# A change to a kernel

A Trainium2 kernel in raw Bass. Each change is traced through the code before it is run; then its result is given, and at the end why.

## The inputs

The reference program's inputs, by name, type and shape:

~~~text
x: float32 [4, 512, 512]
ctx_1024: float32 [4, 512, 256]
g_xattn: float32 [4]
g_ffn: float32 [4]
L0_xattn_in_proj_w: float32 [512, 256]
L0_xattn_conv_w: float32 [512, 1, 4]
L0_xattn_conv_b: float32 [512]
L0_xattn_x_proj_w: float32 [48, 512]
L0_xattn_dt_proj_w: float32 [512, 16]
L0_xattn_dt_proj_b: float32 [512]
L0_xattn_A_log: float32 [512, 16]
L0_xattn_D: float32 [512]
L0_ffn_w_gate: float32 [512, 2048]
L0_ffn_w_up: float32 [512, 2048]
L0_ffn_w_down: float32 [2048, 512]
L1_xattn_Wq: float32 [128, 256]
L1_xattn_bq: float32 [128]
L1_xattn_Wk: float32 [128, 256]
L1_xattn_bk: float32 [128]
L1_ffn_gate_w: float32 [1408, 512]
L1_ffn_up_w: float32 [1408, 512]
L1_ffn_down_w: float32 [512, 1408]
L1_ffn_gate_s: float32 [1408]
L1_ffn_up_s: float32 [1408]
L1_ffn_down_s: float32 [512]
L2_xattn_in_proj_w: float32 [512, 256]
L2_xattn_conv_w: float32 [512, 4]
L2_xattn_conv_b: float32 [512]
L2_xattn_x_proj_w: float32 [48, 512]
L2_xattn_dt_proj_w: float32 [512, 16]
L2_xattn_dt_proj_b: float32 [512]
L2_xattn_A_log: float32 [512, 16]
L2_xattn_D: float32 [512]
L2_ffn_gate_w: float32 [512, 1536]
L2_ffn_up_w: float32 [512, 1536]
L2_ffn_down_w: float32 [1536, 512]
L2_ffn_gate_scale: float32 [1536]
L2_ffn_up_scale: float32 [1536]
L2_ffn_down_scale: float32 [512]
L3_xattn_Wq: float32 [512, 2048]
L3_xattn_Wk: float32 [256, 2048]
L3_xattn_Wv: float32 [256, 2048]
L3_xattn_Wo: float32 [2048, 512]
L3_xattn_gq: float32 [128]
L3_xattn_gk: float32 [128]
L3_ffn_w1: float32 [2048, 512]
L3_ffn_b1: float32 [2048]
L3_ffn_gamma: float32 [2048]
L3_ffn_beta: float32 [2048]
L3_ffn_w2: float32 [512, 2048]
L3_ffn_b2: float32 [512]
~~~

## The kernel

This version passes the check below. Parts that the changes do not touch are left out, as marked.

~~~python
from contextlib import ExitStack
import numpy as np
import concourse.bass as bass
from concourse import mybir
P = 128
B, S, D = 4, 512, 512
CD = 256
NT = S // P
NK = D // P
CK = CD // P
EPS = 1e-5
F32 = mybir.dt.float32
BF16 = mybir.dt.bfloat16
I32 = mybir.dt.int32
ALU = mybir.AluOpType
ACT = mybir.ActivationFunctionType
AX = mybir.AxisListType
DI, DS, DC, DR = 512, 16, 4, 16
XP = DR + 2 * DS
# ... lines 20 to 26 stand in the diff
def kv_slot(n, last):
    i = n - (DS - KV_HEADS)
    return i if 0 <= i < (KV_HEADS - KV_LEAD if last else KV_HEADS) else None
def mamba_tiles(last):
    names = []
    for n in range(DS):
        names += [("h", n, t) for t in range(4)]
        if kv_slot(n, last) is not None:
            names += [("kv", kv_slot(n, last), half) for half in range(2)]
        if n == 0:
            names += [("in", 1, e) for e in range(NE)]
        if n == 2 and not last:
            names += [("in", 0, e) for e in range(NE)]
        if n == 3:
            names += [("x", 1)]
        if n in (4, 5):
            names += [("dt", 1, 2 * (n - 4) + e) for e in range(2)]
        if n == 8 and not last:
            names += [("x", 0)]
        if n in (9, 10) and not last:
            names += [("dt", 0, 2 * (n - 9) + e) for e in range(2)]
        if n == 14:
            names += [("z", t) for t in range(4)]
        if n == 15 and not last:
            names += [("c", 0), ("c", 1)]
    return {name: i for i, name in enumerate(names)}
FIRST_TILES = {name: i for i, name in enumerate(
    [("in", 0, e) for e in range(NE)] + [("kv", i, half) for i in range(2) for half in range(2)]
    + [("x", 0), ("c", 0), ("c", 1)] + [("dt", 0, e) for e in range(NE)]
    + [("kv", i, half) for i in range(2, KV_LEAD) for half in range(2)])}
BATCH_TILES, LAST_TILES = mamba_tiles(False), mamba_tiles(True)
assert len(BATCH_TILES) % 4 == 0
GROUPS = {0: (4, 4, 4, 4), 1: (3, 3, 3, 2), 2: (3, 3, 3, 3)}
TILES = {s: sum(g) for s, g in GROUPS.items()}
TILE_COLS = 3 * D
EARLY = 8
SLOT = 4 * TILE_COLS
H, HD = 16, 128
HEAD_Q, HEAD_KV = NK * HD, CK * 2 * HD
F3 = 2048
NF = F3 // P
BIT_CHUNK = 2 * NK * F3 // B
BIT_PIECE = BIT_CHUNK // H
BIT_W = 23600 - NK * F3 // 2
RND = 1.5 * 2.0**23
STAGES = 8
def small_layout():
    at, n = {}, 0
    for m in (0, 1):
        for name, w in (("cw", NE * DC), ("cb", NE), ("dtb", NE), ("alog", NE * DS), ("dd", NE)):
            at[name, m] = (n, w)
            n += w
    for s in (1, 2):
        for name in ("gs", "us"):
            at[name, s] = (n, TILES[s])
            n += TILES[s]
    for name in ("bq", "bk", "gq", "gk"):
        at[name] = (n, 1)
        n += 1
    return at, n
SMALL, NSMALL = small_layout()
ROWS = {"g": (0, 8), "ds1": (8, D), "ds2": (8 + D, D), "b2": (8 + 2 * D, D), "b1": (8 + 3 * D, F3),
        "gamma": (8 + 3 * D + F3, F3), "beta": (8 + 3 * D + 2 * F3, F3)}
NROWS = 8 + 3 * D + 3 * F3
def flamingo(nc, x_d, ctx_d, small_d, rows_d, min_d, mdt_d, ffn_d, qk_d, head_d, wo_d, bit_d, out_d, stages=STAGES):
    with ExitStack() as stack:
        def sb(name, cols, dt=F32, parts=P):
            return stack.enter_context(nc.sbuf_tensor(name, [parts, cols], dt))
        def sem(name):
            return stack.enter_context(nc.semaphore(name))
        xres = sb("xres", B * NT * D)
        ln = sb("ln", NT * D)
        lnT = sb("lnT", NK * S)
        ctx = sb("ctx", CK * S)
        ident = sb("ident", P)
        small = sb("small", NSMALL)
        gates = sb("gates", 16)
        stat = sb("stat", 160)
        idle = sb("idle", 1)
        ones = sb("ones", P)
# ... lines 107 to 116 left out
        acc_stash = nc.dram_tensor("acc_stash", (P, NE * S), F32, kind="Internal").ap()
# ... lines 118 to 141 left out
        (m_h0, m_h1, m_delta, m_du, m_dA0, m_dA1, m_hT, m_zT, m_bcs, m_xd, m_cT, m_pad, m_diag, m_kctx, m_kv0, m_kv1) = split(
# ... lines 143 to 148 left out
        m_acc = (xres[:, (B - 1) * NT * D:B * NT * D], m_nd)
        m_bc = [m_bcs[:, i * S:(i + 1) * S] for i in range(NBC)]
        hT3, zT3, cT3 = t3(m_hT, NT), t3(m_zT, NT), t3(m_cT, NT)
# ... lines 152 to 203 left out
        tile_filled, tile_taken = sem("tile_filled"), sem("tile_taken")
# ... lines 205 to 219 left out
        acc_added, acc_loaded = sem("acc_added"), sem("acc_loaded")
# ... lines 221 to 316 left out
        def _(sp):
# ... lines 318 to 334 left out
            def mamba(stage):
# ... lines 336 to 342 left out
                def body(b, last):
# ... lines 344 to 347 left out
                    for n in range(DS):
# ... lines 349 to 361 left out
                        if n == ACC_LOAD:
                            sp.wait_ge(acc_added, b * (len(ACC) * 16) + len(ACC) * 16)
                            sp.dma_start(m_acc[last], acc_stash).then_inc(acc_loaded, 16)
# ... lines 365 to 446 left out
                    if i % 2 == 0 and i // 2 + 2 < B:
                        load_ctx(i // 2 + 2, a_qk, i + 4)
                    sp.wait_ge(r_rounded, i + 1)
                    sp.dma_start(w_stash[:, i * PIECE // 2:(i + 1) * PIECE // 2], r_out[i % 2]).then_inc(r_stored[i % 2], 16)
                    if i + 2 < EARLY:
                        load_raw(i + 2)
            def attention3(stage):
                def load_queries(h, count):
                    sp.wait_ge(h_qp, count)
                    sp.dma_start(h_w[h % 2], head_d[h * P:(h + 1) * P, 0:HEAD_Q]).then_inc(h_wloaded[h % 2], 16)
                def body(b, last):
                    for h in range(H):
                        sp.wait_ge(h_pv, b * H + max(h - 1, 0))
                        sp.dma_start(h_kv[h % 2], kv_stashed(b, h)).then_inc(h_kv_loaded[h % 2], 16)
                        if h + 2 < H or not last:
                            load_queries((h + 2) % H, b * H + (h + 1))
                        if h >= 2:
                            sp.wait_ge(b_wq_ready, b * H + (h - 1))
                        else:
                            sp.wait_ge(b_wq_ready, b * H)
                        sp.dma_start(h_bit[h % 2], bit_d[:, bass.ds(b * BIT_CHUNK + h * BIT_PIECE, BIT_PIECE)]
                                     ).then_inc(b_wloaded[h % 2], 16)
                sp.wait_ge(x_done, B * stage)
                for parity in range(2):
                    sp.wait_ge(kv_stored[parity], B * KV_HEADS * 16)
                for i in range(3):
                    sp.wait_ge(gk_stored[i], GK_STORES[i] * 16)
                for h in range(2):
                    sp.dma_start(h_w[h], head_d[h * P:(h + 1) * P, 0:HEAD_Q]).then_inc(h_wloaded[h], 16)
                sp.dma_start(wo3, wo_d.rearrange("(h p) n -> p h n", p=P)).then_inc(h_wo_loaded, 16)
                batches(sp, body)
            def bitnet(stage):
                sp.wait_ge(h_out_ready, B * H)
                for buf, name, arrived in ((b_b1, "b1", b_b1_loaded), (b_gamma, "gamma", b_rloaded),
                                           (b_beta, "beta", b_rloaded), (b_b2, "b2", b_rloaded)):
                    at, n = ROWS[name]
                    sp.dma_start(buf, rows_d[:, at:at + n].partition_broadcast(P)).then_inc(arrived, 16)
            plan = [lambda: mamba(0), lambda: (ffn(1, 0), load_constants()), lambda: attention1(2), lambda: ffn(3, 1),
                    lambda: gate_mamba(4), lambda: ffn8(5), lambda: attention3(6), lambda: bitnet(7)]
            for run in plan[:stages]:
                run()
            for b in range(B):
                if stages == 8:
                    sp.wait_ge(b_done, NT * (b + 1))
                else:
                    sp.wait_ge(x_done, B * (stages - 1) + b + 1)
                sp.dma_start(out_d[b * S:(b + 1) * S, :].rearrange("(t p) d -> p t d", p=P),
                             t3(xres[:, b * NT * D:(b + 1) * NT * D], NT)).then_inc(out_stored, 16)
            sp.wait_ge(out_stored, 16 * B)
        @block.gpsimd
        def _(pool):
            nc.gpsimd.memset(ident[:, :], 0.0).then_inc(ident_ready, 1)
            pool.wait_ge(ident_ready, 1)
            nc.gpsimd.affine_select(out=ident[:, :], in_=ident[:, :], compare_op=ALU.not_equal, fill=1.0, base=0,
                                    pattern=[[-1, P]], channel_multiplier=1).then_inc(ident_ready, 1)
            nc.gpsimd.memset(ones[:, :], 1.0).then_inc(ident_ready, 1)
            pool.wait_ge(ident_ready, 2)
            nc.gpsimd.tensor_copy(identb_, ident[:, :]).then_inc(ident_ready, 1)
            nc.gpsimd.memset(idle[:, :], 0.0).then_inc(ident_ready, 1)
            pool.wait_ge(ident_ready, 5)
            def wait(sem, value, count):
                pool.wait_ge(sem, value)
                pool.wait_ge(zeros_added, count)
                nc.gpsimd.tensor_tensor(idle[:, :], idle[:, :], idle[:, :], ALU.add).then_inc(zeros_added, 1)
            KV_FIRST, KV_WAITS = 2 * KV_LEAD, 2 * KV_HEADS + len(ACC)
            KV_ALL = KV_WAITS * B
            def store_unit(place, index, count, next_head, i):
                for half in range(2):
                    wait(tile_taken, index[half] + 1, count + half)
                    pool.dma_start(place[:, half * 4 * HD:(half + 1) * 4 * HD], m_kv[half]).then_inc(kv_stored[half], 16)
                if next_head is not None:
                    pool.dma_start(m_kvw[i % 2], head_d[next_head * P:(next_head + 1) * P, HEAD_Q:]
                                   ).then_inc(kvw_loaded[i % 2], 16)
            def store_kv(b, last):
                tile = batch_tiles(b, last)
                slots = KV_HEADS - KV_LEAD if last else KV_HEADS
                count = b * KV_WAITS + KV_FIRST
                for n in range(DS):
                    if n in ACC:
                        if n > ACC[0]:
                            pool.wait_ge(acc_added, b * (len(ACC) * 16) + ACC.index(n) * 16)
                        wait(tile_taken, tile("h", n, NT - 1)[0] + 1, count)
                        count += 1
                        pool.dma_start(acc_stash, m_acc[last], accum_op=ALU.add if n > ACC[0] else ALU.bypass
                                       ).then_inc(acc_added, 16)
                    i = kv_slot(n, last)
                    if i is not None:
                        h = (KV_LEAD + i) % KV_HEADS
                        place = kv_stashed(b + (1 if i >= KV_HEADS - KV_LEAD else 0), h)
                        store_unit(place, [tile("kv", i, half)[0] for half in range(2)], count,
                                   None if last and i + 2 >= slots else (h + 2) % KV_HEADS, i)
                        count += 2
            def store_late(k):
                b, h = k // LATE, KV_HEADS + k % LATE
                wait(gk_taken, 2 * k + 2, KV_ALL + 2 * (B * (4 + 2 * STATES) - 2) + k)
                pool.dma_start(kv_stashed(b, h), g_kv[k % 3]).then_inc(gk_stored[k % 3], 16)
            def feed_states(stage, s):
                pool.wait_ge(x_done, B * stage)
                if s == 0:
                    pool.wait_ge(stash_stored, B * 48)
                    pool.wait_ge(bc_stored[1], B * 16)
                else:
                    pool.wait_ge(s_y_stored, B * 16)
                WAITS = 4 + 2 * STATES
                pool.dma_start(s_delta, stashed(0, 0)).then_inc(s_delta_loaded, 16)
                pool.dma_start(s_du, stashed(1, 0)).then_inc(s_du_loaded, 16)
                def body(b, last):
                    before = b * WAITS + (s * (B * WAITS - 2) + KV_ALL)
                    wait(s_y_stored, b * 16 + s * B * 16, before)
                    pool.dma_start(s_y, stashed(2, b)).then_inc(s_y_loaded, 16)
                    for j in range(STATES):
                        n = s * STATES + j
                        wait(s_dBu_ready, state(s, b, j), before + (1 + 2 * j))
                        pool.dma_start(s_B, bc_row(1, b, n)).then_inc(s_B_loaded, 16)
                        wait(s_hC_ready, state(s, b, j), before + (2 + 2 * j))
                        pool.dma_start(s_C, bc_row(1, b, DS + n)).then_inc(s_C_loaded, 16)
                    at = before + (1 + 2 * STATES)
                    if not last:
                        wait(s_dA_ready, state(s, b, STATES), at)
                        pool.dma_start(s_delta, stashed(0, b + 1)).then_inc(s_delta_loaded, 16)
                        wait(s_dBu_ready, state(s, b, STATES), at + 1)
                        pool.dma_start(s_du, stashed(1, b + 1)).then_inc(s_du_loaded, 16)
                    wait(s_y_added, state(s, b, STATES), at + (0 if last else 2))
                    pool.dma_start(stashed(2, b), s_y).then_inc(s_y_stored, 16)
                batches(pool, body)
            for i in range(KV_LEAD):
                store_unit(kv_stashed(0, i), [first_tiles("kv", i, half)[0] for half in range(2)], 2 * i,
                           (i + 2) % KV_HEADS, i)
            batches(pool, store_kv)
            for half in range(2):
                pool.wait_ge(kv_stored[half], B * KV_HEADS * 16)
            if stages > 1:
                feed_states(1, 0)
            if stages > 3:
                feed_states(3, 1)
                for k in range(B * LATE):
                    store_late(k)
            if stages > 1:
                pool.wait_ge(s_y_stored, B * 16 * (2 if stages > 3 else 1))
            if stages > 3:
                for i in range(3):
                    pool.wait_ge(gk_stored[i], GK_STORES[i] * 16)
        @block.scalar
        def _(act):
            chain = Chain(act, act_chain)
            act.wait_ge(small_loaded, 32)
            nc.scalar.activation(gates[:, 8:16], gates[:, 0:8], ACT.Tanh).then_inc(gates_ready, 1)
            for m in range(2):
                nc.scalar.activation(const(("alog", m)), const(("alog", m)), ACT.Exp).then_inc(gates_ready, 1)
            act.wait_ge(consts_ready, 1)
            def take_lnT(stage, b):
                for k in range(NK):
                    act.wait_ge(tr_done, (b + B * LNT[stage]) * NK + (k + 1))
                    last = nc.scalar.activation(lnT3[:, k, :], ps[:, 4 + k, :], ACT.Copy)
                last.then_inc(lnT_ready, 1)
            def state_decay(s, b, j):
                if j == 0:
                    act.wait_ge(s_delta_loaded, b * 16 + (s * B * 16 + 16))
                act.wait_ge(s_scan_done, state(s, b, j))
                n = s * STATES + j
                for e in range(NE):
                    last = nc.scalar.activation(t3(s_dA, NE)[:, e, 1:], t3(s_delta, NE)[:, e, 1:], ACT.Exp,
                                                scale=t3(const(("alog", 1)), NE)[:, e, n:n + 1])
                last.then_inc(s_dA_ready, 1)
            def mamba(stage):
                alog = t3(const(("alog", 0)), NE)
                delta3, e3 = t3(m_delta, NE), t3(m_e, NE)
# ... lines 614 to 666 left out
                def body(b, last):
                    front_b, front_a = 2 * b + 1, 2 * b + 2
                    tile = batch_tiles(b, last)
                    for n in range(DS):
# ... lines 671 to 714 left out
                        turned = t3(m_acc[last] if n in ACC and n % 2 else m_hT, NT)
                        sent = sum(m in ACC for m in range(n - 1))
                        if n - 2 in ACC and (n in ACC or n % 2 == 0):
                            act.wait_ge(acc_added, b * (len(ACC) * 16) + sent * 16)
# ... lines 719 to 923 left out
        def _(pe):
# ... lines 925 to 930 left out
                    last.then_inc(tr_done, 1)
            def product(out, parts, more=None):
                for i, (lhsT, rhs) in enumerate(parts):
                    last = nc.tensor.matmul(out, lhsT, rhs, start=(i == 0), stop=(i == len(parts) - 1))
                return last
            def mamba(stage):
                u3, diag3 = t3(m_u, NE), t3(m_diag, NE)
                def free(i):
                    if not (isinstance(i, int) and i < 4):
                        pe.wait_ge(tile_taken, i - 3)
                def inproj(m, ctx_count, tile):
                    pe.wait_ge(ctx_loaded, ctx_count * 16)
                    for e in range(NE):
                        i, bank = tile("in", m, e)
                        free(i)
                        product(ps[:, bank, :], [(win[m][:, c, e * P:(e + 1) * P], ctx3[:, c, :]) for c in range(CK)]
                                ).then_inc(tile_filled, 1)
                def xproj(f, m, tile):
                    w3 = t3(m_next[m][0], NE)
                    i, bank = tile("x", m)
                    free(i)
                    pe.wait_ge(u_ready, f + 1)
                    product(ps[0:XP, bank, :], [(wxp[m][:, e, :], w3[:, e, :]) for e in range(NE)]).then_inc(tile_filled, 1)
                def turn_c(tile):
                    for half in range(2):
                        i, bank = tile("c", half)
                        for j in range(2):
                            t = 2 * half + j
                            mm = nc.tensor.transpose(ps[:, bank, j * XP:(j + 1) * XP], m_xd[0:XP, t * P:(t + 1) * P],
                                                     ident[0:XP, 0:XP])
                        mm.then_inc(tile_filled, 1)
                def keys_values(slot, ctx_count, weights, tile):
                    w = t3(m_kvw[slot % 2], CK)
                    pe.wait_ge(kctx_loaded, ctx_count * 16)
                    if isinstance(weights, int) and weights == 0:
                        pe.wait_ge(kvw_first, 32)
                    else:
                        pe.wait_ge(kvw_loaded[slot % 2], weights * 16)
                    for half in range(2):
                        i, bank = tile("kv", slot, half)
                        free(i)
                        for j in range(2):
                            t = 2 * half + j
                            mm = product(ps[:, bank, j * 256:(j + 1) * 256],
                                         [(kctx3[:, c, t * P:(t + 1) * P], w[:, c, :]) for c in range(CK)])
                        mm.then_inc(tile_filled, 1)
                def dt(m, half, tile):
                    pe.wait_ge(tile_taken, tile("x", m)[0] + 1)
                    for e in (2 * half, 2 * half + 1):
                        i, bank = tile("dt", m, e)
                        free(i)
                        product(ps[:, bank, :], [(wdt[m][:, e * P:(e + 1) * P], m_xd[0:DR, :])]).then_inc(tile_filled, 1)
                def body(b, last):
                    tile = batch_tiles(b, last)
                    for n in range(DS):
                        h3 = t3(m_h[n % 2], NE)
                        pe.wait_ge(scan_done, b * DS + (n + 1))
                        for t in range(NT):
                            i, bank = tile("h", n, t)
                            free(i)
                            for e in range(NE):
                                mm = nc.tensor.transpose(ps[:, bank, e * P:(e + 1) * P], h3[:, e, t * P:(t + 1) * P], ident[:, :])
                            mm.then_inc(tile_filled, 1)
                        slot = kv_slot(n, last)
                        if slot is not None:
                            keys_values(slot, b + (2 if slot >= KV_HEADS - KV_LEAD else 1),
                                        b * (KV_HEADS // 2) + (KV_LEAD + slot) // 2, tile)
                        if n == 0:
                            pe.wait_ge(y_ready, b)
                        if n == ACC_AT:
                            pe.wait_ge(acc_loaded, b * 16 + 16)
                            for t in range(NT):
                                mm = nc.tensor.matmul(ps[:, t, :], ident[:, :], t3(m_acc[last], NT)[:, t, :], start=False, stop=False)
                            mm.then_inc(nsum_done, 1)
                        if n not in ACC:
                            for t in range(NT):
                                pe.wait_ge(tile_taken, tile("h", n, t)[0] + 1)
                                mm = nc.tensor.matmul(ps[:, t, :], ident[:, :], hT3[:, t, :], start=(n == 0), stop=(n == DS - 1))
                            mm.then_inc(nsum_done, 1)
                        if n == 0:
# ... lines 1011 to 1017 stand in the diff
                        if n == 2 and not last:
                            inproj(0, b + 2, tile)
                        if n == 3:
                            xproj(2 * b + 1, 1, tile)
                        if n in (4, 5):
                            dt(1, n - 4, tile)
                        if n == 8 and not last:
                            xproj(2 * b + 2, 0, tile)
                        if n in (9, 10) and not last:
                            dt(0, n - 9, tile)
                        if n == 14:
                            pe.wait_ge(ln_ready, b + (B * stage + 1))
                            for k in range(NT):
                                i, bank = tile("z", k)
                                free(i)
                                for t in range(NT):
                                    mm = nc.tensor.transpose(ps[:, bank, t * P:(t + 1) * P], ln3[:, t, k * P:(k + 1) * P], ident[:, :])
                                mm.then_inc(tile_filled, 1)
                        if n == 15 and not last:
                            turn_c(tile)
                pe.wait_ge(mw_loaded[0], 32)
                inproj(0, 1, first_tiles)
                for i in range(2):
                    keys_values(i, 1, i // 2, first_tiles)
                xproj(0, 0, first_tiles)
                pe.wait_ge(tile_taken, first_tiles("c", 1)[0] - 3)
                pe.wait_ge(tile_taken, first_tiles("x", 0)[0] + 1)
                turn_c(first_tiles)
                dt(0, 0, first_tiles)
                dt(0, 1, first_tiles)
                for i in range(2, KV_LEAD):
                    keys_values(i, 1, i // 2, first_tiles)
                pe.wait_ge(diag_ready, 1)
                batches(pe, body)
                pe.wait_ge(tile_taken, batch_tiles(B - 1, True)("h", DS - 1, NT - 1)[0] + 1)
            def gate_mamba(stage):
                w4 = g_kvw.rearrange("p (i c n) -> p i c n", i=LATE, c=CK)
                def units(first, last):
                    for k in range(first, last):
                        b, i = divmod(k, LATE)
                        if i == 0:
                            pe.wait_ge(gk_loaded[b % 2], b // 2 * 16 + 16)
                        if k >= 2:
                            pe.wait_ge(gk_taken, 2 * k - 2)
                        for half in range(2):
                            for j in range(2):
                                t = 2 * half + j
                                mm = product(ps[:, 4 + 2 * (k % 2) + half, j * 256:(j + 1) * 256],
                                             [(g_kctx[b % 2][:, c, t * P:(t + 1) * P], w4[:, i, c, :]) for c in range(CK)])
                            mm.then_inc(gk_filled, 1)
                def gate(b):
                    y3 = t3(g_y[b % 2], NE)
                    pe.wait_ge(g_y_ready, b + 1)
                    pe.wait_ge(x_done, B * stage + b)
                    for t in range(NT):
                        for e in range(NE):
                            mm = nc.tensor.transpose(ps[:, t, e * P:(e + 1) * P], y3[:, e, t * P:(t + 1) * P], ident[:, :])
                        mm.then_inc(g_tr, 1)
                pe.wait_ge(sg_ready, TILE_BASE[2])
                pe.wait_ge(h_ready, TILE_BASE[2])
                pe.wait_ge(gkw_loaded, LATE * 16)
                units(0, 3)
                gate(0)
                units(3, 6)
                gate(1)
                units(6, 10)
                gate(2)
                units(10, 13)
                pe.wait_ge(gk_taken, 26)
                transpose_ln(stage + 1, 0)
                gate(3)
                pe.wait_ge(lnT_ready, B * LNT[stage + 1] + 1)
                units(13, B * LATE)
            def ffn(stage, s):
                T = TILES[s]
                if s:
                    pe.wait_ge(x_done, B * stage)
                transpose_ln(stage, 0)
                def body(b, last):
                    first = [0]
# ... lines 1098 to 1351 left out
        def _(dve):
# ... lines 1353 to 1363 left out
            def rsqrt(out, a, n, tmp):
# ... lines 1365 to 1367 left out
                link(v.tensor_scalar(out.bitcast(I32), out.bitcast(I32), -1.0, float(0x5F3759DF), ALU.mult, ALU.add))
                for _ in range(3):
                    link(v.tensor_tensor(sq, out, out, ALU.mult))
                    link(v.tensor_tensor(sq, sq, half, ALU.mult))
                    link(v.scalar_tensor_tensor(out=out, in0=sq, scalar=1.5, in1=out, op0=ALU.add, op1=ALU.mult))
            def layernorm(stage, b):
# ... lines 1374 to 1381 left out
                link(v.tensor_scalar(var, mv.rearrange("p (t c) -> p t c", c=2)[:, :, 1], EPS, None, ALU.add))
# ... lines 1383 to 1392 left out
            def add_x(stage, b, t, product):
                return v.scalar_tensor_tensor(out=x_tile(b, t), in0=product, scalar=tg(stage), in1=x_tile(b, t),
                                              op0=ALU.mult, op1=ALU.add)
            def state_step(s, b, i):
# ... lines 1397 to 1406 left out
                elif k == 1:
                    dve.wait_ge(s_dA_ready, before + 1)
                    dve.wait_ge(s_dBu_ready, before + 1)
                    v.tensor_tensor_scan(s_h, s_dA, s_h, 0.0, ALU.mult, ALU.add).then_inc(s_scan_done, 1)
# ... lines 1411 to 1414 left out
                else:
# ... lines 1416 to 1418 left out
                    v.tensor_tensor(s_y, s_y, s_h, ALU.add).then_inc(s_y_added, 1)
            def mamba(stage):
                def convolve(f, m, tile):
                    cw, conv3 = t3(const(("cw", m)), NE), t3(m_next[m][0], NE)
                    for j in range(DC - 1, -1, -1):
                        for e in range(NE):
# ... lines 1425 to 1427 left out
                            else:
                                ins = v.scalar_tensor_tensor(out=conv3[:, e, :], in0=pad3[:, e, j:j + S],
                                                             scalar=cw[:, e, j:j + 1], in1=conv3[:, e, :],
                                                             op0=ALU.mult, op1=ALU.add)
# ... lines 1432 to 1434 left out
                def softplus(f, m):
                    nd = m_next[m][1]
                    dve.wait_ge(sp_exp, f + 1)
                    link(v.tensor_scalar(m_w, m_e, 1.0, None, ALU.add))
# ... lines 1439 to 1442 left out
                def take_next(f, b):
                    dve.wait_ge(sp_ln, f + 1)
                    dve.wait_ge(sp_corrected, f + 1)
                    v.tensor_tensor(m_delta, m_nd, m_w, ALU.add).then_inc(delta_ready, 1)
                def state_of(b, n):
# ... lines 1448 to 1452 left out
                    v.tensor_tensor_scan(h, m_dA[n % 2], h, 0.0, ALU.mult, ALU.add).then_inc(scan_done, 1)
                def body(b, last):
                    front_b, front_a = 2 * b + 1, 2 * b + 2
                    tile = batch_tiles(b, last)
                    for n in range(1, DS):
# ... lines 1458 to 1474 left out
                        if n == 10:
                            dve.wait_ge(sp_ln, front_b + 1)
                            dve.wait_ge(sp_corrected, front_b + 1)
                            link(v.tensor_tensor(m_nd2, m_nd2, m_w, ALU.add))
# ... lines 1479 to 1499 left out
                    v.scalar_tensor_tensor(out=x, in0=m_zT, scalar=tg(stage), in1=x, op0=ALU.mult, op1=ALU.add
# ... lines 1501 to 1532 left out
            def top2(raw, out):
# ... lines 1534 to 1538 left out
                v.tensor_tensor(sm[:, 0, :], c[:, 0, :], c[:, 1, :], ALU.add)
                v.tensor_tensor(sm[:, 1, :], c[:, 3, :], c[:, 4, :], ALU.add)
                v.tensor_tensor(sm[:, 2, :], c[:, 1, :], c[:, 3, :], ALU.add)
                link(v.tensor_tensor(sm[:, 3, :], c[:, 2, :], c[:, 4, :], ALU.add))
                v.tensor_tensor(sm[:, 0, :], sm[:, 0, :], c[:, 2, :], ALU.add)
                v.tensor_tensor(sm[:, 1, :], sm[:, 1, :], c[:, 0, :], ALU.subtract)
                v.tensor_tensor(sm[:, 2, :], sm[:, 2, :], c[:, 5, :], ALU.subtract)
                link(v.tensor_tensor(sm[:, 3, :], sm[:, 3, :], c[:, 5, :], ALU.add))
# ... lines 1547 to 1550 left out
            def round_fp8(out, w, tmp):
                link(v.tensor_scalar(tmp.bitcast(I32), w.bitcast(I32), 0x7F800000, None, ALU.bitwise_and))
                link(v.tensor_scalar(tmp, tmp, 2.0**-6, 1.5 * 2.0**20, ALU.max, ALU.mult))
                link(v.tensor_tensor(w, w, tmp, ALU.add))
# ... lines 1555 to 1560 left out
            def ffn(stage, s):
# ... lines 1562 to 1569 left out
                def body(b, last):
# ... lines 1571 to 1600 left out
                    for t in range(NT):
# ... lines 1602 to 1604 left out
                        else:
                            tmp = t3(f_tmp, NT)[:, t, :]
                            link(v.tensor_tensor(tmp, ps[:, t, :], f_ds, ALU.mult))
                            ins = v.tensor_tensor(x_tile(b, t), x_tile(b, t), tmp, ALU.add)
# ... lines 1609 to 1615 left out
            def ffn8(stage):
# ... lines 1617 to 1629 left out
                def sum_abs(c):
                    dve.wait_ge(b_abs_loaded, c * 16 + 16)
                    v.tensor_reduce(stat[:, bass.ds(c + 120, 1)], e_bit, AX.X, ALU.add, apply_absolute_value=True
                                    ).then_inc(b_wabs, 1)
                def body(b, first, last):
# ... lines 1635 to 1660 left out
                    for t in range(NT):
                        dve.wait_ge(ffn_done, (b + B * 2) * NT + (t + 1))
                        link(v.tensor_tensor(e_out, ps[:, t, :], e_ds, ALU.mult))
                        ins = v.tensor_tensor(x_tile(b, t), x_tile(b, t), e_out, ALU.add)
# ... lines 1665 to 1722 left out
            def bit_front(c):
# ... lines 1724 to 1732 left out
                link(v.tensor_scalar(var, mv.rearrange("p (t c) -> p t c", c=2)[:, :, 1], EPS, None, ALU.add))
# ... lines 1734 to 1739 left out
                dq1, diag3 = dq1s[c % 2], b_diag3[c % 2]
# ... lines 1741 to 1744 left out
                for t in range(NT):
                    v.tensor_scalar(diag3[:, t, :], ident[:, :], inv[:, t:t + 1], None, ALU.mult)
                    last = v.tensor_scalar(nx3[:, t, :], nx3[:, t, :], sc[:, t:t + 1], RND, ALU.mult, ALU.add)
# ... lines 1748 to 1752 left out
            def attention3(stage):
# ... lines 1754 to 1759 left out
                def take_sums(b, h):
                    dve.wait_ge(h_qss, b * H + (h + 1))
                    v.tensor_scalar(qsums, ps[:, 1, 0:NT], HD * EPS, None, ALU.add).then_inc(h_qss_used, 1)
                def normalize(b, h):
# ... lines 1764 to 1766 left out
                    link(v.tensor_reduce(ksums, ksq, AX.X, ALU.add))
                    link(v.tensor_scalar(ksums, ksums, 1.0 / HD, EPS, ALU.mult, ALU.add))
# ... lines 1769 to 1772 left out
                def bit_scales():
                    dve.wait_ge(b_sum, 1)
                    link(v.tensor_copy(bit_sum, ps[:, 0, 0:B]))
                    for i in range(B):
                        pair = i // 2 * 2
                        ins = v.tensor_tensor(bit_mean[:, i:i + 1], bit_sum[:, pair:pair + 1], bit_sum[:, pair + 1:pair + 2], ALU.add)
# ... lines 1779 to 1781 left out
                def round_bit(b, h):
                    w = h_bit[h % 2]
                    dve.wait_ge(b_wloaded[h % 2], b * (H // 2 * 16) + (h // 2 + 1) * 16)
                    link(v.tensor_scalar(w, w, bit_inv[:, bass.ds(b, 1)], RND, ALU.mult, ALU.add))
# ... lines 1786 to 1822 left out
            def bitnet(stage):
                def final(u):
                    dve.wait_ge(b_mm2, u + 1)
                    link(v.scalar_tensor_tensor(out=b_tmp, in0=ps[:, 7, :], scalar=dq2[:, u % 2:u % 2 + 1], in1=b_b2,
                                                op0=ALU.mult, op1=ALU.add))
                    x = xres[:, u * D:(u + 1) * D]
                    v.scalar_tensor_tensor(out=x, in0=b_tmp, scalar=tg(stage), in1=x, op0=ALU.mult, op1=ALU.add
                                           ).then_inc(b_done, 1)
                def normalize(u, j):
# ... lines 1832 to 1835 left out
                    link(v.tensor_scalar(var, squares[:, i], 1.0 / F3, EPS, ALU.mult, ALU.add))
                    link(v.scalar_tensor_tensor(out=ga, in0=ga, scalar=mean[:, i], in1=b_gamma, op0=ALU.add, op1=ALU.mult))
                    rsqrt(rs, var, 1, tmp)
                    link(v.scalar_tensor_tensor(out=ga, in0=ga, scalar=rs, in1=b_beta, op0=ALU.mult, op1=ALU.add))
# ... lines 1840 to 1913 left out
~~~

## The check

Each version is built for the chip and then run in the instruction-level simulator with its race detector on. The run must end, and the outputs must be finite and agree with the reference within bounds. A version can fail by a data race, a semaphore race, a deadlock, NaN or inf, wrong values, a read of memory that it has not written, or a refusal by the build. The simulator fills memory that was never written with NaN and refuses most reads of bytes that still belong to an earlier tile.

## Change 1, to the kernel above

~~~diff
--- before.py
+++ after.py
@@ -20,7 +20,7 @@
 NE = DI // P
 NBC = 2
 KV_HEADS, KV_LEAD = 12, 6
-ACC = (1, 3, 5, 7, 9, 11)
+ACC = tuple(range(1, 12))
 ACC_LOAD, ACC_AT = 13, 14
 ACC_SUMMED = sum(n not in ACC for n in range(ACC_AT)) + 1
 SUMS = DS - len(ACC) + 1
@@ -1011,7 +1011,7 @@
                             for t in range(NT):
                                 for e in range(NE):
                                     mm = nc.tensor.matmul(ps[:, t, e * P:(e + 1) * P], u3[:, e, t * P:(t + 1) * P],
-                                                          diag3[:, e, :], start=(0 in ACC), stop=False)
+                                                          diag3[:, e, :], start=False, stop=False)
                             mm.then_inc(Du_summed, 1)
                             pe.wait_ge(mw_loaded[1], 32)
                             inproj(1, b + 1, tile)
~~~

### Trace

1. Hunk one: `ACC` grows from the six odd states to `tuple(range(1, 12))`, eleven states. It feeds `ACC_SUMMED`, `SUMS`, `KV_WAITS`, the `acc_added` thresholds, PE's `if n not in ACC`, ACT's `turned`, and the Pool transfers into `acc_stash`. Hunk two: `start=(0 in ACC)` becomes `start=False` on the Du matmuls into PSUM banks 0 to 3.

2. Hunk two first. 0 is in neither the old nor the new tuple, so the value was False already. At n=0, `start=(n == 0)` on the `hT3` matmuls opens each bank over all 512 columns, and the Du matmuls then add in PE program order. Nothing changes there.

3. Do the PE sums still count right? States not in `ACC` are 0, 12, 13, 14, 15: five increments of `nsum_done`, plus one at `ACC_AT` = 14, giving 6. `SUMS` = 16 - 11 + 1 = 6. `ACC_SUMMED` = 3 (0, 12, 13) + 1 = 4, the position of the load's matmul. These agree. The last matmul at n=15 has stop, and start stays only at n=0.

4. Do the Pool counts hold? `KV_WAITS` = 24 + 11 = 35 and `store_kv` raises `count` once per state in `ACC` and by two per kv slot: 35 in a full batch. The last batch has 6 slots, so 12 + 11 = 23 from its base; with the 12 lead waits the total is 12 + 3*35 + 23 = 140 = `KV_ALL`. No hang arises from `zeros_added`.

5. Semaphore `acc_added`: Pool waits `b*176 + ACC.index(n)*16` before each transfer after the first, so one accumulate is in flight at a time. That satisfies the DMA page of the Trainium skill, which says an accumulate reads its destination and writes it later, and that only the full count shows landed data. SP at n=13 waits for `b*176 + 176`, which is all eleven. In the next batch n=1 is a bypass copy issued without a fresh `acc_added` wait, but `tile_taken` for h of state 1 comes long after; the load's completion is consumed by PE at n=14 before its later tiles. That ordering closes.

6. Which buffer does each state use? ACT writes `turned = t3(m_acc[last] if n in ACC and n % 2 else m_hT, NT)`. State 1 goes to `m_acc[last]`, state 2 to `m_hT`, state 3 to `m_acc[last]`, state 10 to `m_hT`, state 11 to `m_acc[last]`. Pool sends `pool.dma_start(acc_stash, m_acc[last], accum_op=...)` for every n in `ACC`, with no parity choice. Under the old tuple all were odd and the two agreed. Now the transfer for n=2 reads the bytes of state 1 again, and state 2 in `m_hT` is sent by nobody. PE skips it too, through `if n not in ACC`.

7. Value effect: the stash receives odd-buffer contents twice for n=2, 4, 6, 8, 10, and states 2, 4, 6, 8, 10 never enter y. The result would be finite but wrong by whole states.

8. Is the extra read ordered with the next ACT write? At n=3, ACT's condition `n - 2 in ACC and (n in ACC or n % 2 == 0)` is true; `sent = sum(m in ACC for m in range(2))` = 1, so it waits for `acc_added >= 16`, the state 1 transfer only. Pool issues the n=2 transfer once state 2's last tile is taken and `acc_added` is 16. ACT has by then passed n=2 and may write state 3 into `m_acc[False]` while that transfer reads the same region of `xres`. Threshold 32 would be needed. At n=5, `sent` = 3, which covers transfers 1 to 3 but not the n=4 read. The same gap recurs at 7, 9 and 11 (`sent` = 9 at n=11, leaving the n=10 read open).

9. Could another wait close it? Lines 671 to 714 are left out, so an additional wait cannot be excluded, but the printed reuse wait is exactly this one, built for two alternating buffers. At n=12 it waits for `sent` = 10, guarding `m_hT` against a transfer that never reads it. At n=2, `0 in ACC` is false, so nothing is asked.

10. Weighing: no deadlock or build rule shows. Two faults come from the same line: the Pool read of `m_acc[last]` for even n is unordered with ACT's write for the next odd n, and the sums are wrong. The race occurs during batch 0, at state 3, well before any output is compared. The forecast is a data race, with wrong values as the alternative should the overlap go unreported.

Verdict before the run: it fails with a data race (chance of passing: 4 in 100).

### Result

The version failed with a data race.

~~~text
RaceCondition: Single-core race (core 0)
WRITE(xres) without proper synchronization with prior op READ(xres) that updates acc_added to 32, but this WRITE only waited on acc_added >= 16. The prior op is SDMA packets on SWDGE queue 0 (qPoolDynamic) engines 0,1,2,3,4,5,6,7,8,9,10,11,12,13,14,15 (#19 on engine 0).
Prior Instruction I-1039 :  PL DMACopy out=[dt.float32@acc_stash_set:[[2048, 128], [1, 2048]]] in=[dt.float32@xres_set+6144:[[8192, 128], [1, 2048]]] queue=qPoolDynamic mode=Copy oob_is_err=True cce_op=AluOpType.add single_packet=False ant_dge_precooked=False  update:S[acc_added]+=16
Current Instruction I-2566 : ACT Activation wait:S[tile_filled]>=R[Activation_tmp_2563] out=[dt.float32@xres_set+6144:[[8192, 128], [1, 512]]] in=[dt.float32@ps_set+3584:[[4096, 128], [1, 512]], 0, dt.float32@room_set+17955:[[35888, 128], [1, 1]], 0] func=ActivationFunctionType.Copy  update:S[tile_taken]++1
~~~

## Trying a fix

Steps 6 and 8 found this: I-1039 is the n=2 add, reading `xres_set+6144`, and I-2566 is ACT's state 3 copy, waiting for 16, not 32. Choosing Pool's source by parity fits ACT's existing wait and sends state 2; raising the threshold would leave it unsent.

~~~diff
--- before.py
+++ after.py
@@ -528,5 +528,5 @@
                         wait(tile_taken, tile("h", n, NT - 1)[0] + 1, count)
                         count += 1
-                        pool.dma_start(acc_stash, m_acc[last], accum_op=ALU.add if n > ACC[0] else ALU.bypass
+                        pool.dma_start(acc_stash, m_acc[last] if n % 2 else m_hT, accum_op=ALU.add if n > ACC[0] else ALU.bypass
                                        ).then_inc(acc_added, 16)
                     i = kv_slot(n, last)
~~~

Each state in `ACC` now leaves from the buffer ACT filled. The write at state n waits for the transfer of n - 2, through n=12, so both buffers are guarded; counts are unchanged. The new risk is `m_hT` at n=2, still read by PE for state 0: that wait is likely in left-out lines, and the run reached state 3 without reporting that write. The patch should probably pass. Chance of passing: 88 in 100.

The patched version passed the check.

The run confirms that the parity choice cures the fault: the check passes with ACT's thresholds as they were, and all eleven states stay in `ACC`. It adds no wait and gives up no part of the change. The wait for PE's read of `m_hT` before n=2 was guessed at from left-out lines; the pass fits it without showing the line. That risk is not new with the patch: ACT already wrote state 2 into `m_hT`, after PE's read of state 0, in the kernel that passed at the start, and the patch changes only Pool's source. The patched version was not run on a chip.

## Why change 1 failed

The rule is in the code and the message: the wait before a buffer is reused must cover the buffer's last reader, and ACT's `sent = sum(m in ACC for m in range(n - 1))` does so here only if each transfer reads the buffer that `turned` named for its state. In the passing kernel `ACC` held only odd states, so Pool's fixed `m_acc[last]` was always the buffer that ACT had filled.

A chip would be harmed too: the DMA may read bytes ACT is overwriting, since `acc_added >= 16` shows only that the transfer of state 1 is complete, and nothing holds ACT's write until the n=2 transfer has read its source.

The trace in hindsight. Step 6 found the missing parity choice, and step 8 turned it into a wait that stops one transfer short at n=3. The recounts of 176, 35, 140, 6 and 4 in steps 3 to 5 hold. Step 9's doubt about left-out lines is settled for n=3, since the message says what the write waited on. The lost even states of steps 6 and 7 are a second effect of the same line. The patched version sends them from `m_hT` and its outputs agree with the reference; the wrong values themselves were never shown by a run.

To carry over. When a change alters which results a consumer takes, check that it reads each one from the buffer the writer filled, and recompute for each reuse which transfer its wait threshold covers.
